# A change to a kernel

A Trainium2 kernel in raw Bass. Each change is traced through the code before it is run; then its result is given, and at the end why.

## The inputs

From the reference program:

~~~python
kernel_name = 'mk_conv_seq_d2_conv_nchw256_r2_9fb0ec'
_drawn_inputs = setup_inputs
def setup_inputs(seed: int=0):
    np.random.seed(seed)
    _w = jnp.asarray
    def _rec_inputs():
        import jax
        import jax.numpy as jnp
        _gk = jax.random.key(seed)
        x = 7.22e-05 + 1 * jax.random.normal(jax.random.fold_in(_gk, 1), (8, 128, 32, 32), jnp.float32)
        return x
    x = _rec_inputs()
    def _L0_conv_setup():
        import jax, jax.numpy as jnp
        import numpy as np
        C = 128
        C_BAR = C // 8
        key = jax.random.key(seed)
        ks = jax.random.split(key, 8)
        B, H, W = (8, 32, 32)
        s = lambda fan_in: 1.0 / np.sqrt(fan_in)
        x = jax.random.normal(ks[0], (B, C, H, W), dtype=jnp.float32)
        Wf = jax.random.normal(ks[1], (C_BAR, C), dtype=jnp.float32) * s(C)
        bf = jax.random.normal(ks[2], (C_BAR,), dtype=jnp.float32) * 0.01
        Wg = jax.random.normal(ks[3], (C_BAR, C), dtype=jnp.float32) * s(C)
        bg = jax.random.normal(ks[4], (C_BAR,), dtype=jnp.float32) * 0.01
        Wh = jax.random.normal(ks[5], (C, C), dtype=jnp.float32) * s(C)
        bh = jax.random.normal(ks[6], (C,), dtype=jnp.float32) * 0.01
        gamma = jnp.full((1,), 0.5, dtype=jnp.float32)
        return {'x': x, 'Wf': Wf, 'bf': bf, 'Wg': Wg, 'bg': bg, 'Wh': Wh, 'bh': bh, 'gamma': gamma}
    _L0_conv_all = _L0_conv_setup()
    _L0_conv_in = {k: v for k, v in _L0_conv_all.items() if k in ('Wf', 'bf', 'Wg', 'bg', 'Wh', 'bh', 'gamma')}
    del _L0_conv_all
    def _L1_conv_setup():
        import jax, jax.numpy as jnp
        import numpy as np
        NUM_GROUPS = 32
        NUM_FEATURES = 128
        EPS = 1e-05
        key = jax.random.key(seed)
        x = jax.random.normal(key, (32, NUM_FEATURES, 32, 32), dtype=jnp.float32)
        gamma = jnp.ones((NUM_FEATURES,), jnp.float32)
        beta = jnp.zeros((NUM_FEATURES,), jnp.float32)
        return {'x': x, 'gamma': gamma, 'beta': beta}
    _L1_conv_all = _L1_conv_setup()
    _L1_conv_in = {k: v for k, v in _L1_conv_all.items() if k in ('gamma', 'beta')}
    del _L1_conv_all
    return {'x': x, 'L0_conv_Wf': _L0_conv_in['Wf'], 'L0_conv_bf': _L0_conv_in['bf'], 'L0_conv_Wg': _L0_conv_in['Wg'], 'L0_conv_bg': _L0_conv_in['bg'], 'L0_conv_Wh': _L0_conv_in['Wh'], 'L0_conv_bh': _L0_conv_in['bh'], 'L0_conv_gamma': _L0_conv_in['gamma'], 'L1_conv_gamma': _L1_conv_in['gamma'], 'L1_conv_beta': _L1_conv_in['beta']}
def setup_inputs(seed=0):
    import zlib
    import numpy as np
    out = dict(_drawn_inputs(seed))
    spreads = {'L1_conv_gamma': (1.0, 0.2), 'L1_conv_beta': (0.0, 0.1)}
    factors = {'L0_conv_bf': 5.102, 'L0_conv_bg': 8.0, 'L0_conv_bh': 3.777}
    for name, (base, spread) in spreads.items():
        noise = np.random.default_rng([zlib.crc32(name.encode()), seed]).standard_normal(out[name].shape)
        drawn = base * np.exp(spread * noise) if base else spread * noise
        out[name] = jnp.asarray(drawn.astype(out[name].dtype))
    for name, factor in factors.items():
        out[name] = (out[name] * factor).astype(out[name].dtype)
    return out
~~~

## The kernel

This version passes the check below. Lines that stand in the diff are not repeated here, as marked.

~~~python
from contextlib import ExitStack
import numpy as np
import concourse.bass as bass
# ... lines 4 to 9 stand in the diff
AX_X = mybir.AxisListType.X
P = 128
BANK = 512
E_SLOTS = 4
# ... lines 14 to 22 stand in the diff
    KP = 4 * 16
    assert C == P and B % 2 == 0 and T % E_SLOTS == 0
    with ExitStack() as ctx:
        def sb(name, shape, dt=F32):
            return ctx.enter_context(nc.sbuf_tensor(name, shape, dt))
        def ps(name, shape):
            return ctx.enter_context(nc.psum_tensor(name, shape, F32))
        def sem(name):
            return ctx.enter_context(nc.semaphore(name))
        x_all = sb("x_all", [P, B, N])
# ... lines 33 to 39 stand in the diff
        g_parts = [sb(f"g_parts{i}", [P, N], F32R) for i in range(2)]
        values = [sb(f"values{i}", [P, T, P]) for i in range(2)]
        probs = [sb(f"probs{i}", [P, N]) for i in range(E_SLOTS)]
        vnorm = [sb(f"vnorm{i}", [P, P]) for i in range(E_SLOTS)]
        nmax = sb("nmax", [P, T])
# ... lines 45 to 52 stand in the diff
        mhalf = sb("mhalf", [P, B])
        cos = sb("cos", [P, P])
        nabs = sb("nabs", [P, P])
        top = sb("top", [P, 8])
        top_at = sb("top_at", [P, 8], U32)
        top_f = sb("top_f", [P, 8])
        member = [sb(f"member{i}", [P, P]) for i in range(PARTNERS)]
        memberT = sb("memberT", [P, P])
        mom = sb("mom", [P, 2 * B])
        msq = sb("msq", [P, B])
        var = sb("var", [P, B])
        inv = sb("inv", [P, B])
        scl = sb("scl", [P, B])
        msc = sb("msc", [P, B])
        shf = sb("shf", [P, B])
# ... lines 68 to 77 stand in the diff
        fg_ready = sem("fg_ready")
        v_proj = sem("v_proj")
        v_ready = sem("v_ready")
        scores = sem("scores")
        max_ready = sem("max_ready")
        exp_done = sem("exp_done")
        rinv_ready = sem("rinv_ready")
# ... lines 85 to 97 stand in the diff
        memberT_ready = sem("memberT_ready")
        mom_made = sem("mom_made")
        var_ready = sem("var_ready")
        inv_ready = sem("inv_ready")
        shift_ready = sem("shift_ready")
        v_out = sem("v_out")
        a_out = sem("a_out")
# ... lines 105 to 144 stand in the diff
                nc.gpsimd.tensor_tensor(rnorm[:, b:b + 1], nsq[:, b:b + 1], mhalf[:, 0:1],
                                        ALU.pow).then_inc(rnorm_ready, 1)
            pool.wait_ge(var_ready, 1)
# ... lines 148 to 159 stand in the diff
                    act.wait_ge(probs_used, g + 1 - E_SLOTS)
# ... lines 161 to 204 stand in the diff
                act.wait_ge(a_out, n + 1)
                act.dma_start(out[b], y_all[:, b, :]).then_inc(stored, 16)
        @block.vector
        def _(dve):
            def row_max(g, t):
                dve.wait_ge(scores, g + 1)
                nc.vector.reduce_max(nmax[:, t % T:t % T + 1], s_ps[t % 2][:, :], AX_X,
                                     negate=True).then_inc(max_ready, 1)
            def normalise_values(g, t, par, fresh=False):
                dve.wait_ge(exp_done, g + 1)
                nc.vector.reciprocal(rinv[:, t:t + 1], rsum[:, t:t + 1]).then_inc(rinv_ready, 1)
                dve.wait_ge(rinv_ready, g + 1)
                if not fresh:
# ... lines 218 to 296 stand in the diff
            step(nc.vector.tensor_copy(top_f[:, :], top_at[:, :]))
            for k in range(PARTNERS):
                step(nc.vector.scalar_tensor_tensor(member[k][:, :], wd[:, IOTA:IOTA + P], top_f[:, k + 1:k + 2],
                                                    ident if k == 0 else member[k - 1][:, :],
                                                    ALU.is_equal, ALU.add))
            dve.wait_ge(member_T, 1)
            nc.vector.tensor_copy(memberT[:, :], w_ps[:, 0:P]).then_inc(memberT_ready, 1)
            dve.wait_ge(mom_made, 1)
            step(nc.vector.tensor_scalar(mom[:, :], o_ps[:, 0:2 * B], 1.0 / ((PARTNERS + 1) * N), None, ALU.mult))
            step(nc.vector.tensor_tensor(msq[:, :], mom[:, 0:B], mom[:, 0:B], ALU.mult))
# ... lines 307 to 333 stand in the diff
                for h in halves:
                    last = nc.tensor.matmul(s_ps[t % 2][:, h], f_parts[par][:, t * P:(t + 1) * P],
                                            g_parts[par][:, h], start=True, stop=True)
                last.then_inc(scores, 1)
            def attend(g, t):
                pe.wait_ge(vn_ready, g + 1)
                for h in halves:
# ... lines 341 to 406 stand in the diff
def kernel(x, L0_conv_Wf, L0_conv_bf, L0_conv_Wg, L0_conv_bg, L0_conv_Wh, L0_conv_bh, L0_conv_gamma,
           L1_conv_gamma, L1_conv_beta):
    import concourse.bacc as bacc
    from concourse.bass_utils import run_bass_kernel_spmd
    f32 = np.float32
    a = {k: np.asarray(v) for k, v in locals().items() if k.startswith(("x", "L"))}
    B, C, Hh, Ww = a["x"].shape
    CB = a["L0_conv_Wf"].shape[0]
    wide = np.zeros((P, WIDE), f32)
    wide[:, WFG:WFG + P] = np.concatenate([a["L0_conv_Wf"].T] * 4 + [a["L0_conv_Wg"].T] * 4, axis=1)
    wide[:, WHT:WHT + P] = a["L0_conv_Wh"].T
# ... lines 418 to 431 stand in the diff
    build(nc, *args)
    r = run_bass_kernel_spmd(nc, [arrays], core_ids=[0])
    return r.results[0]["out_dram"].reshape(B, C, Hh, Ww)
~~~

## The check

Each version is built for the chip and then run in the instruction-level simulator with its race detector on. The run must end, and the outputs must be finite and agree with the reference within bounds. A version can fail by a data race, a semaphore race, a deadlock, NaN or inf, wrong values, a read of memory that it has not written, or a refusal by the build. The simulator fills memory that was never written with NaN and refuses most reads of bytes that still belong to an earlier tile.

## Change 1, to the kernel above

~~~diff
--- before.py
+++ after.py
@@ -4,6 +4,7 @@
 from concourse import mybir
 F32 = mybir.dt.float32
 F32R = mybir.dt.float32r
+BF16 = mybir.dt.bfloat16
 U32 = mybir.dt.uint32
 ALU = mybir.AluOpType
 ACT = mybir.ActivationFunctionType
@@ -14,9 +15,10 @@
 PARTNERS = 3
 NORM_FLOOR = 1e-12
 GN_EPS = 1e-5
-WFG, WHT, BH, IDENT, IOTA, WIDE = 0, 128, 256, 384, 512, 640
-C_BFG, C_NMASK, C_GAMMA, C_GNG, C_GNB, COLS = 0, 1, 2, 3, 4, 5
-def build(nc, x, wide, cols, out):
+WARM_UPS = 8
+WFG, BFG, NMASK, GAMMA, GNG, GNB, WHT = 0, 128, 129, 130, 131, 132, 133
+BH, IDENT, IOTA, WIDE = WHT + 128, WHT + 256, WHT + 384, WHT + 512
+def build(nc, x, wide, out):
     B, C, N = x.shape
     T = N // P
     H = N // BANK
@@ -33,7 +35,7 @@
         y_all = sb("y_all", [P, B, N])
         x_cur = sb("x_cur", [P, N])
         wd = sb("wd", [P, WIDE])
-        cl = sb("cl", [P, COLS])
+        warm = sb("warm", [P, BANK], BF16)
         fg32 = sb("fg32", [P, N])
         fg_neg = sb("fg_neg", [P, N], F32R)
         f_parts = [sb(f"f_parts{i}", [P, N], F32R) for i in range(2)]
@@ -45,8 +47,10 @@
         rsum = sb("rsum", [P, T])
         rinv = sb("rinv", [P, T])
         squares = sb("squares", [P, N])
-        y_n = sb("y_n", [P, N])
-        y_nT = sb("y_nT", [P, T, P])
+        y_cur = sb("y_cur", [P, N])
+        yT = sb("yT", [P, T, P])
+        gram_rows = sb("gram_rows", [P, P])
+        last_halves = sb("last_halves", [P, 2, H])
         stats = sb("stats", [P, 2 * B])
         nsq = sb("nsq", [P, B])
         rnorm = sb("rnorm", [P, B])
@@ -68,10 +72,14 @@
         s_ps = [ps(f"s_ps{i}", [P, N]) for i in range(2)]
         o_ps = ps("o_ps", [P, N])
         w_ps = ps("w_ps", [P, N])
+        head_in = [sem("head_in0"), sem("head_in1")]
         x_in = [sem("x_in0"), sem("x_in1")]
+        wfg_in = sem("wfg_in")
         const_in = sem("const_in")
         cur_in = sem("cur_in")
-        set_up = sem("set_up")
+        warm_set = sem("warm_set")
+        halves_set = sem("halves_set")
+        zeros_set = sem("zeros_set")
         fg_proj = sem("fg_proj")
         fg_copied = sem("fg_copied")
         neg_ready = sem("neg_ready")
@@ -85,13 +93,17 @@
         vn_ready = sem("vn_ready")
         probs_used = sem("probs_used")
         y_ready = sem("y_ready")
+        y_kept = sem("y_kept")
         sq_ready = sem("sq_ready")
+        sums_ready = sem("sums_ready")
         nsq_ready = sem("nsq_ready")
         rnorm_ready = sem("rnorm_ready")
-        yn_ready = sem("yn_ready")
         yT_made = sem("yT_made")
         yT_ready = sem("yT_ready")
+        yT_second = sem("yT_second")
         gram_made = sem("gram_made")
+        gram_scaled = sem("gram_scaled")
+        gram_turned = sem("gram_turned")
         gram_added = sem("gram_added")
         tail = sem("tail")
         member_T = sem("member_T")
@@ -105,40 +117,52 @@
         stored = sem("stored")
         ident = wd[:, IDENT:IDENT + P]
         halves = [slice(h * BANK, (h + 1) * BANK) for h in range(H)]
+        TH = T // H
+        L = B - 1
         ACT_IMAGES = [b for b in range(B) if b % 3 == 2]
         VEC_IMAGES = [b for b in range(B) if b % 3 != 2]
+        def image(stack, b):
+            return stack[:, bass.ds(b, 1), :].rearrange("p a n -> p (a n)")
+        def run_stages(engine, stage):
+            stage(0, 0, first=True, previous=False, turn=False)
+            stage(1, 1, turn=False)
+            with engine.Fori(0, B // 2 - 2) as i:
+                stage(2 * i + 2, 0, x_count=16 * i + 32)
+                stage(2 * i + 3, 1, x_count=16 * i + 32)
+            stage(B - 2, 0, load_ahead=False, x_count=8 * B)
+            stage(B - 1, 1, project=False)
         block = ctx.enter_context(nc.Block())
         @block.sync
         def _(sp):
             def load(b, par):
                 sp.dma_start(x_all[:, b, :], x[b]).then_inc(x_in[par], 16)
-            def stage(b, par, load_ahead=True, first=False):
-                sp.wait_ge(v_proj, b + 1)
-                sp.wait_ge(x_in[1 - par], 16 * ((b + 1 - (1 - par)) // 2 + 1) if first else 8 * (b + 1 - (1 - par)) + 16)
-                sp.dma_start(x_cur[:, :], x_all[:, b + 1, :]).then_inc(cur_in, 16)
-                if load_ahead:
-                    load(b + 2, par)
-            sp.dma_start(x_cur[:, :], x[0]).then_inc(cur_in, 16)
-            sp.dma_start(cl[:, :], cols).then_inc(const_in, 16)
-            load(0, 0)
+            def stage(b, par, first=False, previous=True, turn=True, project=True, load_ahead=True, x_count=16):
+                if project:
+                    sp.wait_ge(v_proj, b + 1)
+                    sp.wait_ge(x_in[1 - par], x_count)
+                    sp.dma_start(x_cur[:, :], x_all[:, b + 1, :]).then_inc(cur_in, 16)
+                    if load_ahead:
+                        load(b + 2, par)
+                if previous:
+                    sp.wait_ge(y_ready, b)
+                    sp.dma_start(y_all[:, b - 1, :], y_cur[:, :]).then_inc(y_kept, 16)
+            for h in range(H):
+                sp.dma_start(x_all[:, 0, halves[h]], x[0][:, halves[h]]).then_inc(head_in[h], 16)
             load(1, 1)
-            sp.wait_ge(x_in[0], 16)
-            stage(0, 0, first=True)
-            with sp.Fori(0, B // 2 - 2) as i:
-                for k in range(2):
-                    stage(2 * i + 1 + k, 1 - k)
-            stage(B - 3, 1)
-            stage(B - 2, 0, load_ahead=False)
+            run_stages(sp, stage)
             for n, b in enumerate(VEC_IMAGES):
                 sp.wait_ge(v_out, n + 1)
                 sp.dma_start(out[b], y_all[:, b, :]).then_inc(stored, 16)
             sp.wait_ge(stored, 16 * B)
         @block.gpsimd
         def _(pool):
-            nc.gpsimd.memset(mhalf[:, :], -0.5).then_inc(set_up, 1)
-            pool.wait_ge(set_up, 5)
+            nc.gpsimd.memset(mhalf[:, :], -0.5).then_inc(halves_set, 1)
+            pool.wait_ge(halves_set, 1)
             for b in range(B):
-                pool.wait_ge(sq_ready, b + 1)
+                if b < L:
+                    pool.wait_ge(sq_ready, b + 1)
+                else:
+                    pool.wait_ge(sums_ready, 1)
                 nc.gpsimd.tensor_scalar(nsq[:, b:b + 1], stats[:, b + B:b + B + 1], NORM_FLOOR ** 2, None,
                                         ALU.max).then_inc(nsq_ready, 1)
                 pool.wait_ge(nsq_ready, b + 1)
@@ -148,12 +172,11 @@
             nc.gpsimd.tensor_tensor(inv[:, :], var[:, :], mhalf[:, :], ALU.pow).then_inc(inv_ready, 1)
         @block.scalar
         def _(act):
-            act.dma_start(wd[:, :], wide).then_inc(const_in, 16)
-            def copy_fg(b):
-                act.wait_ge(fg_proj, b + 1)
-                act.wait_ge(fg_ready, 2 * b)
-                nc.scalar.activation(fg32[:, :], w_ps[:, :], ACT.Identity,
-                                     bias=cl[:, C_BFG:C_BFG + 1]).then_inc(fg_copied, 1)
+            act.dma_start(wd[:, 0:WHT], wide[:, 0:WHT]).then_inc(wfg_in, 16)
+            act.dma_start(wd[:, WHT:WIDE], wide[:, WHT:WIDE]).then_inc(const_in, 16)
+            def copy_fg(columns):
+                nc.scalar.activation(fg32[:, columns], w_ps[:, columns], ACT.Identity,
+                                     bias=wd[:, BFG:BFG + 1]).then_inc(fg_copied, 1)
             def exp(g, t, fresh=False):
                 act.wait_ge(max_ready, g + 1)
                 if not fresh:
@@ -161,44 +184,41 @@
                 nc.scalar.activation(probs[t % E_SLOTS][:, :], s_ps[t % 2][:, :], ACT.Exp,
                                      bias=nmax[:, t % T:t % T + 1],
                                      accum_out=rsum[:, t % T:t % T + 1]).then_inc(exp_done, 1)
-            def square(b):
-                act.wait_ge(y_ready, b + 1)
-                nc.scalar.activation(squares[:, :], y_all[:, bass.ds(b, 1), :].rearrange("p a n -> p (a n)"),
-                                     ACT.Square, accum_out=stats[:, bass.ds(b + B, 1)]).then_inc(sq_ready, 1)
-            def normalise(b):
-                act.wait_ge(rnorm_ready, b + 1)
-                nc.scalar.activation(y_n[:, :], y_all[:, bass.ds(b, 1), :].rearrange("p a n -> p (a n)"),
-                                     ACT.Copy, scale=rnorm[:, bass.ds(b, 1)]).then_inc(yn_ready, 1)
-            def copy_yT(b):
-                act.wait_ge(yT_made, b + 1)
-                act.wait_ge(gram_added, b + 1)
-                nc.scalar.activation(y_nT[:, :, :].rearrange("p t c -> p (t c)"), w_ps[:, :],
-                                     ACT.Copy).then_inc(yT_ready, 1)
-            def stage(b, project=True, previous=True, first=False):
+            def stage(b, par, first=False, previous=True, turn=True, project=True, load_ahead=True, x_count=16):
                 for t in range(T):
                     if project or t + 2 < T:
                         exp(b * T + t + 2, t + 2, fresh=first and t + 2 < E_SLOTS)
                     if t == 0 and previous:
-                        square(b - 1)
+                        act.wait_ge(y_ready, b)
+                        nc.scalar.activation(squares[:, :], y_cur[:, :], ACT.Square,
+                                             accum_out=stats[:, bass.ds(b - 1 + B, 1)]).then_inc(sq_ready, 1)
                     if t == 1 and project:
-                        copy_fg(b + 1)
-                    if t == 1 and previous:
-                        normalise(b - 1)
+                        act.wait_ge(fg_proj, b + 1 + H)
+                        act.wait_ge(fg_ready, 2 * b + H + 2)
+                        copy_fg(slice(0, N))
                     if t == 3 and previous:
-                        copy_yT(b - 1)
-            act.wait_ge(const_in, 32)
-            copy_fg(0)
+                        act.wait_ge(yT_made, b)
+                        nc.scalar.activation(yT[:, :, :].rearrange("p t c -> p (t c)"), w_ps[:, :],
+                                             ACT.Copy).then_inc(yT_ready, 1)
+            act.wait_ge(wfg_in, 16)
+            for h in range(H):
+                act.wait_ge(fg_proj, h + 1)
+                copy_fg(halves[h])
             exp(0, 0, fresh=True)
             exp(1, 1, fresh=True)
-            stage(0, previous=False, first=True)
-            with act.Fori(0, B // 2 - 1) as i:
-                for k in range(2):
-                    stage(2 * i + 1 + k)
-            stage(B - 1, project=False)
-            square(B - 1)
-            normalise(B - 1)
-            copy_yT(B - 1)
+            run_stages(act, stage)
+            act.wait_ge(y_ready, L + 1)
+            nc.scalar.activation(squares[:, halves[0]], y_all[:, L, halves[0]], ACT.Square,
+                                 accum_out=last_halves[:, 1, 0:1]).then_inc(sq_ready, 1)
+            act.wait_ge(yT_made, L + 1)
+            act.wait_ge(gram_made, L)
+            nc.scalar.activation(yT[:, 0:TH, :].rearrange("p t c -> p (t c)"), s_ps[0][:, halves[0]],
+                                 ACT.Copy).then_inc(yT_ready, 1)
+            act.wait_ge(y_ready, L + 2)
+            nc.scalar.activation(squares[:, halves[1]], y_all[:, L, halves[1]], ACT.Square,
+                                 accum_out=last_halves[:, 1, 1:2]).then_inc(sq_ready, 1)
             act.wait_ge(shift_ready, 1)
+            act.wait_ge(y_kept, 16 * L)
             for n, b in enumerate(ACT_IMAGES):
                 nc.scalar.activation(y_all[:, b, :], y_all[:, b, :], ACT.Identity, bias=shf[:, b:b + 1],
                                      scale=scl[:, b:b + 1]).then_inc(a_out, 1)
@@ -218,79 +238,96 @@
                     dve.wait_ge(probs_used, g + 1 - E_SLOTS)
                 nc.vector.tensor_scalar(vnorm[t % E_SLOTS][:, :], values[par][:, t, :], rinv[:, t:t + 1], None,
                                         ALU.mult).then_inc(vn_ready, 1)
-            def split_fg(b, par):
-                dve.wait_ge(fg_copied, b + 1)
-                nc.vector.tensor_scalar(fg_neg[:, :], fg32[:, :], cl[:, C_NMASK:C_NMASK + 1], None,
+            def high_parts(columns):
+                nc.vector.tensor_scalar(fg_neg[:, columns], fg32[:, columns], wd[:, NMASK:NMASK + 1], None,
                                         ALU.mult).then_inc(neg_ready, 1)
-            def parts_g(b, par):
-                dve.wait_ge(neg_ready, b + 1)
-                nc.vector.tensor_tensor(g_parts[par][0:KP, :], fg32[KP:P, :], fg_neg[KP:P, :].bitcast(F32),
+            def parts(to, rows, columns):
+                nc.vector.tensor_tensor(to[0:KP, columns], fg32[rows, columns], fg_neg[rows, columns].bitcast(F32),
                                         ALU.add).then_inc(fg_ready, 1)
-            def parts_f(b, par):
-                nc.vector.tensor_tensor(f_parts[par][0:KP, :], fg32[0:KP, :], fg_neg[0:KP, :].bitcast(F32),
-                                        ALU.add).then_inc(fg_ready, 1)
+            f_rows, g_rows = slice(0, KP), slice(KP, P)
             def add_value_bias(b, par):
                 dve.wait_ge(v_proj, b + 1)
                 bias = wd[:, BH:BH + P].rearrange("p (a c) -> p a c", a=1).to_broadcast([P, T, P])
                 nc.vector.tensor_tensor(values[par][:, :, :], w_ps[:, :].rearrange("p (t c) -> p t c", c=P),
                                         bias, ALU.add).then_inc(v_ready, 1)
-            def residual(b):
+            def residual(b, first):
                 dve.wait_ge(probs_used, T * (b + 1))
-                nc.vector.scalar_tensor_tensor(y_all[:, bass.ds(b, 1), :].rearrange("p a n -> p (a n)"), o_ps[:, :],
-                                               cl[:, C_GAMMA:C_GAMMA + 1],
-                                               x_all[:, bass.ds(b, 1), :].rearrange("p a n -> p (a n)"),
+                if not first:
+                    dve.wait_ge(y_kept, 16 * b)
+                    dve.wait_ge(sq_ready, b)
+                    dve.wait_ge(yT_made, b)
+                nc.vector.scalar_tensor_tensor(y_cur[:, :], o_ps[:, :], wd[:, GAMMA:GAMMA + 1], image(x_all, b),
                                                ALU.mult, ALU.add,
                                                accum_out=stats[:, bass.ds(b, 1)]).then_inc(y_ready, 1)
-            def add_gram(b):
+            def scale_gram(b, product):
                 dve.wait_ge(gram_made, b + 1)
+                dve.wait_ge(rnorm_ready, b + 1)
+                nc.vector.tensor_scalar(gram_rows[:, :], product, rnorm[:, bass.ds(b, 1)], 1.0 / B,
+                                        ALU.mult, ALU.mult).then_inc(gram_scaled, 1)
+            def add_gram(b, turned):
+                dve.wait_ge(gram_turned, b + 1)
                 dve.wait_ge(gram_added, b + 1)
-                nc.vector.tensor_tensor(cos[:, :], w_ps[:, 0:P], cos[:, :], ALU.add).then_inc(gram_added, 1)
-            def stage(b, par, project=True, previous=True, first=False, gram=True):
+                nc.vector.scalar_tensor_tensor(cos[:, :], turned, rnorm[:, bass.ds(b, 1)], cos[:, :],
+                                               ALU.mult, ALU.add).then_inc(gram_added, 1)
+            def stage(b, par, first=False, previous=True, turn=True, project=True, load_ahead=True, x_count=16):
                 for t in range(T):
                     normalise_values(b * T + t, t, par, fresh=first and t < E_SLOTS)
                     if t == 0 and previous:
-                        residual(b - 1)
+                        residual(b - 1, first=not turn)
+                    if t == 0 and turn:
+                        scale_gram(b - 2, w_ps[:, 0:P])
                     if project or t + 2 < T:
                         row_max(b * T + t + 2, t + 2)
-                    if t == 1 and gram:
-                        add_gram(b - 2)
+                    if t == 1 and turn:
+                        add_gram(b - 2, w_ps[:, BANK:BANK + P])
                     if project:
                         if t == 2:
-                            split_fg(b + 1, 1 - par)
-                            parts_g(b + 1, 1 - par)
+                            dve.wait_ge(fg_copied, b + 1 + H)
+                            high_parts(slice(0, N))
+                            dve.wait_ge(neg_ready, b + 1 + H)
+                            parts(g_parts[1 - par], g_rows, slice(0, N))
                         if t == 3:
-                            parts_f(b + 1, 1 - par)
+                            parts(f_parts[1 - par], f_rows, slice(0, N))
                         if t == 6:
                             add_value_bias(b + 1, 1 - par)
+            nc.vector.memset(warm[:, :], 0.0).then_inc(warm_set, 1)
             for i in range(2):
-                nc.vector.memset(f_parts[i][KP:P, :].bitcast(F32), 0.0).then_inc(set_up, 1)
-                nc.vector.memset(g_parts[i][KP:P, :].bitcast(F32), 0.0).then_inc(set_up, 1)
+                nc.vector.memset(f_parts[i][KP:P, :].bitcast(F32), 0.0).then_inc(zeros_set, 1)
+                nc.vector.memset(g_parts[i][KP:P, :].bitcast(F32), 0.0).then_inc(zeros_set, 1)
             nc.vector.memset(cos[:, :], 0.0).then_inc(gram_added, 1)
-            dve.wait_ge(set_up, 5)
-            dve.wait_ge(const_in, 32)
-            split_fg(0, 0)
-            parts_g(0, 0)
-            parts_f(0, 0)
-            add_value_bias(0, 0)
+            dve.wait_ge(wfg_in, 16)
+            for h in range(H):
+                dve.wait_ge(fg_copied, h + 1)
+                high_parts(halves[h])
+                dve.wait_ge(neg_ready, h + 1)
+                parts(g_parts[0], g_rows, halves[h])
+            parts(f_parts[0], f_rows, slice(0, 2 * P))
+            parts(f_parts[0], f_rows, slice(2 * P, N))
             row_max(0, 0)
             row_max(1, 1)
-            stage(0, 0, previous=False, first=True, gram=False)
-            stage(1, 1, gram=False)
-            with dve.Fori(0, B // 2 - 2) as i:
-                for k in range(2):
-                    stage(2 * i + 2 + k, k)
-            stage(B - 2, 0)
-            stage(B - 1, 1, project=False)
-            residual(B - 1)
-            add_gram(B - 2)
-            add_gram(B - 1)
+            dve.wait_ge(const_in, 16)
+            add_value_bias(0, 0)
+            run_stages(dve, stage)
+            dve.wait_ge(probs_used, T * B)
+            for h in range(H):
+                nc.vector.scalar_tensor_tensor(y_all[:, L, halves[h]], o_ps[:, halves[h]], wd[:, GAMMA:GAMMA + 1],
+                                               x_all[:, L, halves[h]], ALU.mult, ALU.add,
+                                               accum_out=last_halves[:, 0, h:h + 1]).then_inc(y_ready, 1)
+            scale_gram(L - 1, w_ps[:, 0:P])
+            dve.wait_ge(yT_made, L + 2)
+            nc.vector.tensor_copy(yT[:, TH:T, :].rearrange("p t c -> p (t c)"), s_ps[0][:, halves[1]]).then_inc(yT_second, 1)
+            add_gram(L - 1, w_ps[:, BANK:BANK + P])
+            dve.wait_ge(sq_ready, L + 2)
+            nc.vector.tensor_tensor(stats[:, :].rearrange("p (a b) -> p a b", a=2)[:, :, L:L + 1], last_halves[:, :, 0:1],
+                                    last_halves[:, :, 1:2], ALU.add).then_inc(sums_ready, 1)
+            scale_gram(L, s_ps[1][:, 0:P])
+            add_gram(L, s_ps[1][:, BANK:BANK + P])
             steps = [0]
             def step(instruction):
                 steps[0] += 1
                 instruction.then_inc(tail, 1)
                 dve.wait_ge(tail, steps[0])
             dve.wait_ge(gram_added, B + 1)
-            step(nc.vector.tensor_scalar(cos[:, :], cos[:, :], 1.0 / B, None, ALU.mult))
             step(nc.vector.scalar_tensor_tensor(nabs[:, :], cos[:, :], -1.0, cos[:, :], ALU.mult, ALU.min))
             step(nc.vector.max(top[:, :], nabs[:, :]))
             step(nc.vector.max_index(top_at[:, :], top[:, :], nabs[:, :]))
@@ -307,27 +344,23 @@
             nc.vector.scalar_tensor_tensor(var[:, :], mom[:, B:2 * B], GN_EPS, msq[:, :], ALU.add,
                                            ALU.subtract).then_inc(var_ready, 1)
             dve.wait_ge(inv_ready, 1)
-            step(nc.vector.tensor_scalar(scl[:, :], inv[:, :], cl[:, C_GNG:C_GNG + 1], None, ALU.mult))
+            step(nc.vector.tensor_scalar(scl[:, :], inv[:, :], wd[:, GNG:GNG + 1], None, ALU.mult))
             step(nc.vector.tensor_tensor(msc[:, :], mom[:, 0:B], scl[:, :], ALU.mult))
-            nc.vector.tensor_scalar(shf[:, :], msc[:, :], -1.0, cl[:, C_GNB:C_GNB + 1], ALU.mult,
+            nc.vector.tensor_scalar(shf[:, :], msc[:, :], -1.0, wd[:, GNB:GNB + 1], ALU.mult,
                                     ALU.add).then_inc(shift_ready, 1)
             dve.wait_ge(shift_ready, 1)
+            dve.wait_ge(y_kept, 16 * L)
             for b in VEC_IMAGES:
                 nc.vector.tensor_scalar(y_all[:, b, :], y_all[:, b, :], scl[:, b:b + 1], shf[:, b:b + 1],
                                         ALU.mult, ALU.add).then_inc(v_out, 1)
         @block.tensor
         def _(pe):
-            def project_fg(b, x_sem, x_count):
-                pe.wait_ge(x_sem, x_count)
-                for h in halves:
-                    last = nc.tensor.matmul(w_ps[:, h], wd[:, WFG:WFG + P],
-                                            x_all[:, bass.ds(b, 1), h].rearrange("p a n -> p (a n)"),
-                                            start=True, stop=True)
-                last.then_inc(fg_proj, 1)
-            def project_values(b):
-                pe.wait_ge(cur_in, 16 * (b + 1))
+            def project_fg(b, h):
+                return nc.tensor.matmul(w_ps[:, halves[h]], wd[:, WFG:WFG + P], image(x_all, b)[:, halves[h]],
+                                        start=True, stop=True)
+            def project_values(source):
                 for t in range(T):
-                    last = nc.tensor.matmul(w_ps[:, t * P:(t + 1) * P], x_cur[:, t * P:(t + 1) * P],
+                    last = nc.tensor.matmul(w_ps[:, t * P:(t + 1) * P], source[:, t * P:(t + 1) * P],
                                             wd[:, WHT:WHT + P], start=True, stop=True)
                 last.then_inc(v_proj, 1)
             def score(t, par):
@@ -341,66 +374,85 @@
                     last = nc.tensor.matmul(o_ps[:, h], vnorm[t % E_SLOTS][:, :], probs[t % E_SLOTS][:, h],
                                             start=(t == 0), stop=(t == T - 1))
                 last.then_inc(probs_used, 1)
-            def transpose_y(b):
-                pe.wait_ge(yn_ready, b + 1)
-                for t in range(T):
-                    last = nc.tensor.transpose(w_ps[:, t * P:(t + 1) * P], y_n[:, t * P:(t + 1) * P], ident)
+            def transposes(source, to, tiles):
+                for t in tiles:
+                    last = nc.tensor.transpose(to[:, t * P:(t + 1) * P], source[:, t * P:(t + 1) * P], ident)
                 last.then_inc(yT_made, 1)
-            def gram(b):
-                pe.wait_ge(yT_ready, b + 1)
-                for t in range(T):
-                    last = nc.tensor.matmul(w_ps[:, 0:P], y_nT[:, t, :], y_nT[:, t, :], start=(t == 0),
-                                            stop=(t == T - 1))
-                last.then_inc(gram_made, 1)
-            def stage(b, par, project=True, previous=True, x_count=None):
+            def turn_gram(b, to):
+                pe.wait_ge(gram_scaled, b + 1)
+                nc.tensor.transpose(to, gram_rows[:, :], ident).then_inc(gram_turned, 1)
+            def stage(b, par, first=False, previous=True, turn=True, project=True, load_ahead=True, x_count=16):
                 for t in range(T):
                     if project or t + 2 < T:
                         pe.wait_ge(exp_done, b * T + t + 1)
                         if t + 2 == T:
-                            pe.wait_ge(fg_ready, 2 * b + 4)
+                            pe.wait_ge(fg_ready, 2 * b + 4 + H)
+                        if first and t == 0:
+                            pe.wait_ge(fg_ready, 2 + H)
                         score((t + 2) % T, par if t + 2 < T else 1 - par)
                     if t == 0 and previous:
                         pe.wait_ge(y_ready, b)
                     attend(b * T + t, t)
+                    if t == 0 and turn:
+                        turn_gram(b - 2, w_ps[:, BANK:BANK + P])
                     if t == 1 and project:
-                        if previous:
+                        if first:
+                            pe.wait_ge(v_ready, 1)
+                        elif turn:
                             pe.wait_ge(gram_added, b)
-                        else:
-                            pe.wait_ge(v_ready, 1)
-                        project_fg(b + 1, x_in[1 - par], x_count)
+                        pe.wait_ge(x_in[1 - par], x_count)
+                        for h in range(H):
+                            last = project_fg(b + 1, h)
+                        last.then_inc(fg_proj, 1)
                     if t == 3 and previous:
                         if project:
-                            pe.wait_ge(fg_copied, b + 2)
+                            pe.wait_ge(fg_copied, b + 1 + H)
                         else:
                             pe.wait_ge(gram_added, b)
-                        transpose_y(b - 1)
+                        transposes(y_cur, w_ps, range(T))
                     if t == 5 and project:
                         if previous:
                             pe.wait_ge(yT_ready, b)
                         else:
-                            pe.wait_ge(fg_copied, 2)
-                        project_values(b + 1)
+                            pe.wait_ge(fg_copied, 1 + H)
+                        pe.wait_ge(cur_in, 16 * (b + 1))
+                        project_values(x_cur)
                 if previous:
                     if project:
                         pe.wait_ge(v_ready, b + 2)
-                    gram(b - 1)
-            pe.wait_ge(const_in, 32)
-            project_fg(0, x_in[0], 16)
-            pe.wait_ge(set_up, 5)
-            pe.wait_ge(fg_copied, 1)
-            project_values(0)
-            pe.wait_ge(fg_ready, 2)
+                    pe.wait_ge(yT_ready, b)
+                    for t in range(T):
+                        last = nc.tensor.matmul(w_ps[:, 0:P], yT[:, t, :], yT[:, t, :], start=(t == 0),
+                                                stop=(t == T - 1))
+                    last.then_inc(gram_made, 1)
+            pe.wait_ge(warm_set, 1)
+            for _ in range(WARM_UPS):
+                nc.tensor.matmul(o_ps[:, halves[0]], warm[:, 0:P], warm[:, :], start=True, stop=True)
+            pe.wait_ge(wfg_in, 16)
+            for h in range(H):
+                pe.wait_ge(head_in[h], 16)
+                project_fg(0, h).then_inc(fg_proj, 1)
+            pe.wait_ge(zeros_set, 4)
+            pe.wait_ge(fg_copied, H)
+            pe.wait_ge(const_in, 16)
+            project_values(x_all[:, 0, :])
+            pe.wait_ge(fg_ready, 1 + H)
             score(0, 0)
             score(1, 0)
-            stage(0, 0, previous=False, x_count=16)
-            with pe.Fori(0, B // 2 - 1) as i:
-                stage(2 * i + 1, 1, x_count=16 * i + 32)
-                stage(2 * i + 2, 0, x_count=16 * i + 32)
-            stage(B - 1, 1, project=False)
-            pe.wait_ge(gram_added, B)
-            transpose_y(B - 1)
-            gram(B - 1)
-            pe.wait_ge(tail, 5 + PARTNERS)
+            run_stages(pe, stage)
+            for h in range(H):
+                pe.wait_ge(y_ready, L + 1 + h)
+                transposes(y_all[:, L, :], s_ps[0], range(h * TH, (h + 1) * TH))
+                if h == 0:
+                    turn_gram(L - 1, w_ps[:, BANK:BANK + P])
+            for h in range(H):
+                pe.wait_ge(*((yT_ready, L + 1), (yT_second, 1))[h])
+                for t in range(h * TH, (h + 1) * TH):
+                    last = nc.tensor.matmul(s_ps[1][:, 0:P], yT[:, t, :], yT[:, t, :], start=(t == 0),
+                                            stop=(t == T - 1))
+            last.then_inc(gram_made, 1)
+            turn_gram(L, s_ps[1][:, BANK:BANK + P])
+            pe.wait_ge(tail, 4 + PARTNERS)
             nc.tensor.transpose(w_ps[:, 0:P], member[PARTNERS - 1][:, :], ident).then_inc(member_T, 1)
             pe.wait_ge(memberT_ready, 1)
             nc.tensor.matmul(o_ps[:, 0:2 * B], memberT[:, :], stats[:, :], start=True, stop=True).then_inc(mom_made, 1)
@@ -418,14 +470,13 @@
     wide[:, BH:BH + P] = a["L0_conv_bh"][None, :]
     wide[:, IDENT:IDENT + P] = np.eye(P, dtype=f32)
     wide[:, IOTA:IOTA + P] = np.arange(P, dtype=f32)[None, :]
-    cols = np.zeros((P, COLS), f32)
-    cols[:, C_BFG] = np.concatenate([a["L0_conv_bf"]] * 4 + [a["L0_conv_bg"]] * 4)
+    wide[:, BFG] = np.concatenate([a["L0_conv_bf"]] * 4 + [a["L0_conv_bg"]] * 4)
     low = np.repeat(np.array([0, 1, 0, 1, 0, 0, 1, 1], f32), CB)
-    cols[:, C_NMASK] = np.where(low > 0, f32(-1), f32(0))
-    cols[:, C_GAMMA] = a["L0_conv_gamma"][0]
-    cols[:, C_GNG] = a["L1_conv_gamma"]
-    cols[:, C_GNB] = a["L1_conv_beta"]
-    arrays = {"x_dram": np.ascontiguousarray(a["x"].reshape(B, C, Hh * Ww)), "wide_dram": wide, "cols_dram": cols}
+    wide[:, NMASK] = np.where(low > 0, f32(-1), f32(0))
+    wide[:, GAMMA] = a["L0_conv_gamma"][0]
+    wide[:, GNG] = a["L1_conv_gamma"]
+    wide[:, GNB] = a["L1_conv_beta"]
+    arrays = {"x_dram": np.ascontiguousarray(a["x"].reshape(B, C, Hh * Ww)), "wide_dram": wide}
     nc = bacc.Bacc("TRN2", target_bir_lowering=False, num_devices=1)
     args = [nc.dram_tensor(k, v.shape, F32, kind="ExternalInput").ap() for k, v in arrays.items()]
     args.append(nc.dram_tensor("out_dram", (B, C, Hh * Ww), F32, kind="ExternalOutput").ap())
~~~

### Trace

1. The hunks in order, with B=8, N=1024, T=8, H=2, L=7:
 - Constants: the `cols` input is dropped. BFG..GNB become columns 128..132 of `wd`, WHT=133, WIDE=645.
 - Buffers: adds `warm`, `y_cur`, `yT`, `gram_rows`, `last_halves`; drops `cl`, `y_n`, `y_nT`.
 - Semaphores: adds head_in, wfg_in, warm_set, halves_set, zeros_set, y_kept, sums_ready, yT_second, gram_scaled, gram_turned.
 - `run_stages`: one stage schedule shared by four engines.
 - SP: x[0] arrives in halves, and `y_cur` is moved to `y_all`.
 - Pool: waits halves_set, and sums_ready for the last image.
 - ACT: half-wise first copy, squares from `y_cur`, yT copy, split ending.
 - DVE: half-wise split, residual to `y_cur`, gram scaled after the product, split ending.
 - PE: warm-ups, raw-y transposes, `turn_gram`, ending in s_ps[0] and s_ps[1].
 - Host: columns written into `wide`.

2. Constants. ACT loads `wd[:, 0:WHT]` (columns 0..132) on wfg_in and 133..644 on const_in. Readers of WFG, BFG, NMASK and GAMMA on PE, ACT and DVE each wait wfg_in 16. WHT, `ident`, BH and IOTA readers wait const_in 16, now one DMA. The host fills every column before use and `build(nc, x, wide, out)` takes three arrays. Closed.

3. Loads. Does x_count still match with image 0 off x_in[0]? x_in[1] counts images 1,3,5,7 and x_in[0] counts 2,4,6. Stage 0 needs image 1: 16. Stage 1 needs image 2: 16, the default. Loop i=0: stage 2 needs image 3 at 32, stage 3 needs image 4 at 32. i=1: stages 4 and 5 need images 5 and 6 at 48. Stage 6 needs image 7: 8*8=64. Before each new load on a semaphore, SP has waited for the earlier one there: stage 1 loads image 3 after stage 0 waited x_in[1] 16. That honours the Trainium skill's DMA warning about two in-flight DMAs sharing a semaphore.

4. x_cur. Image 0 values now come from `x_all[:, 0, :]`, after both head_in waits. Stage 0 puts image 1 in x_cur after v_proj 1, and PE waits cur_in 16. Stage 6: cur_in 112, seven DMAs. Each DMA waits v_proj b+1, which itself needed cur_in 16*b. Closed.

5. Start. fg_proj 1 and 2 release ACT's halves, each half of `w_ps` being its own bank, so PE in bank 1 and ACT in bank 0 do not meet. fg_copied reaches 2, neg_ready 2, fg_ready 4 (two g halves, f 0:256, f 256:1024). PE waits `1 + H` = 3 before scores 0 and 1, which read f columns 0:256 and all of g. It waits 4 before score 2. Zero rows are covered by zeros_set 4.

6. Does `normalise_values(0)` read values before the bias add, now that row_max precedes it? `reciprocal` is issued after the add and rinv_ready 1 is waited before the read. The Trainium skill calls the VectorE queue strict FIFO and says a semaphore or an intervening DVE op removes the stale read; here there are both. Closed.

7. Steady counts. Stage b: fg_proj b+1+H (stage 0: 3), fg_copied and neg_ready likewise. ACT's overwrite of fg32 waits fg_ready 2b+4: 4 at b=0, matching step 5. PE at t=6 waits 2b+6: 6 after stage 0's two parts. Stage 6 wants 18 = 4+14. Closed.

8. w_ps in stage 1. Here `first` and `turn` are both false, so nothing at t=1 guards `project_fg(2)`. Last user: DVE's `add_value_bias(1)`. PE waited y_ready 1 at t=0, and `residual(0)` follows that add on DVE in order, so the add is complete. Then: ACT copies fg, PE waits fg_copied 4 and transposes, ACT copies yT (yT_ready 1), PE projects values, DVE adds (v_ready 3), PE waits it and makes gram 0 in bank 0 (gram_made 1).

9. Stage 2. DVE: residual(1), then scale_gram(0) on gram_made 1 and rnorm_ready 1, giving gram_scaled 1. PE has already scored t=2, waited y_ready 2, attended, and then turns into `w_ps[:, BANK:BANK + P]`, bank 1, whose values reader was closed by v_ready 3. DVE's row_max needs only the issued score. At t=1 add_gram waits gram_turned 1 and gram_added 1, producing 2, which PE waits before project_fg(3). No cycle. Row scaling, turning and row scaling give r_i r_j G_ij / B for symmetric G, so the dropped final `1.0 / B` is accounted for.

10. y_cur. residual(b) waits y_kept 16b, sq_ready b and yT_made b. For b=1 these cover the SP copy, ACT square and PE transpose of image 0; for b=6 they are 96, 6 and 6. `first=not turn` skips them only at stage 1, when y_cur has never been used. SP's copy for image 0 needs only v_proj 2, x_in[0] 16 and y_ready 1, so it does not wait on stage 2. yT is overwritten by ACT after yT_made b, issued by PE behind the preceding gram in program order.

11. Stage 7. add_gram(5) makes gram_added 7; PE waits 7 before transposing image 6. yT_ready 7, gram_made 7. Sixteen-step y_kept totals 112 = 16*L, waited by both ACT and DVE before in-place normalisation.

12. Ending. DVE writes `y_all[:, L, halves[h]]`, y_ready 8 and 9. PE transposes half 0 to s_ps[0] bank 0, yT_made 8, then waits gram_scaled 7. DVE's scale_gram(6) needs gram_made 7 and rnorm_ready 7, both from earlier work, so it arrives. PE transposes half 1 to the other bank, yT_made 9. ACT reads bank 0 after 8 and gram_made 7; DVE reads bank 1 after 9. s_ps was last read by exp and row_max, covered by vn_ready 64 requiring exp_done 64.

13. Could DVE read `last_halves` early? sq_ready 9 comes after ACT's wait on y_ready 9, so both sums and both squares exist. Operands are [128,2,1], written to stats columns 7 and 15. sums_ready 1 releases Pool, rnorm_ready 8. PE waits yT_ready 8 and yT_second 1, accumulates eight tiles in s_ps[1] bank 0 with one start, gram_made 8. The turn goes to bank 1; gram_turned 8; gram_added 9 = B+1. gram_rows is rewritten only after add_gram(6) saw gram_turned 7.

14. Tail. One step is removed: nabs, max, max_index, top_f are 4, plus 3 members = 7 = `4 + PARTNERS`. Closed.

15. Warm-ups write zeros to o_ps bank 0 after warm_set; attend later starts anew with `start=(t == 0)`. `warm` is bf16 on both sides and [128,512] wide, one bank. New PSUM readers are only ACT and DVE, each with one PSUM tensor. `rnorm[:, bass.ds(b, 1)]` as a DVE scalar is a [P,1] fp32 pointer; the Trainium skill does not say more about a register-held one, so a small build doubt remains.

16. Weighing: no fault was found. The riskiest new access is residual's rewrite of the single `y_cur` while SP, ACT and PE read it, closed by `dve.wait_ge(y_kept, 16 * b)` and its two neighbours. The residual risk is the register-addressed scalar and rounding in the partner choice. The forecast is a pass.

Verdict before the run: it passes the check (chance of passing: 88 in 100).

### Result

The version passed the check.

## Why change 1 passed

A near version failed with a semaphore race:

~~~text
SemaphoreRace: DVE (I-1029) increments semaphore 129:yT_ready from 8 to 9 and is not ordered after PE (I-1684)'s wait for it >= 8, which can be met by Activation (I-469) (incremented it to 8) and also by this update: on hardware the wait may pass after either.
~~~

From that version to this one:

~~~diff
--- before.py
+++ after.py
@@ -101,4 +101,5 @@
         yT_made = sem("yT_made")
         yT_ready = sem("yT_ready")
+        yT_second = sem("yT_second")
         gram_made = sem("gram_made")
         gram_scaled = sem("gram_scaled")
@@ -315,5 +316,5 @@
             scale_gram(L - 1, w_ps[:, 0:P])
             dve.wait_ge(yT_made, L + 2)
-            nc.vector.tensor_copy(yT[:, TH:T, :].rearrange("p t c -> p (t c)"), s_ps[0][:, halves[1]]).then_inc(yT_ready, 1)
+            nc.vector.tensor_copy(yT[:, TH:T, :].rearrange("p t c -> p (t c)"), s_ps[0][:, halves[1]]).then_inc(yT_second, 1)
             add_gram(L - 1, w_ps[:, BANK:BANK + P])
             dve.wait_ge(sq_ready, L + 2)
@@ -446,5 +447,5 @@
                     turn_gram(L - 1, w_ps[:, BANK:BANK + P])
             for h in range(H):
-                pe.wait_ge(yT_ready, L + 1 + h)
+                pe.wait_ge(*((yT_ready, L + 1), (yT_second, 1))[h])
                 for t in range(h * TH, (h + 1) * TH):
                     last = nc.tensor.matmul(s_ps[1][:, 0:P], yT[:, t, :], yT[:, t, :], start=(t == 0),
~~~

The place that could most easily have broken is the split ending, where two engines fill the two halves of `yT`. ACT copies half 0 after `act.wait_ge(yT_made, L + 1)`, which is 8, and `act.wait_ge(gram_made, L)`. DVE copies half 1 after `dve.wait_ge(yT_made, L + 2)`, which is 9. PE issues both transpose groups without waiting for ACT's copy, so nothing orders the two copies.

In the near version both added to `yT_ready`, which stood at 7 after the earlier images. The message names DVE's update from 8 to 9 as unordered after PE's wait for at least 8, a wait that ACT's update or DVE's can meet. If DVE's came first, PE would start the last Gram product on the half `yT[:, 0:TH, :]` that ACT had not yet copied (not run).

Here DVE's copy ends in `.then_inc(yT_second, 1)`, and PE waits `*((yT_ready, L + 1), (yT_second, 1))[h]`. So `yT_ready` is incremented by ACT alone and reaches 8 only through ACT's half-0 copy, and `yT_second` has one increment, from DVE. The rule is the message's: a wait must not be one that can also be met by an increment from another engine that is ordered neither after the wait nor after the increments it counts. The simulator's pass settles nothing about the chip.

The trace in hindsight. Steps 12 and 13 decided it: they give each half its producer and have PE wait for `yT_ready` 8 and `yT_second` 1. Step 13 states those counts but does not ask what one shared semaphore would allow. Step 16 ranks the rewrite of `y_cur` as riskiest instead. That rewrite is indeed closed by the `y_kept`, `sq_ready` and `yT_made` waits, but the near run broke at `yT_ready`. The pass settles step 15's doubt for the build and the simulator: the scalar `rnorm[:, bass.ds(b, 1)]` was accepted. It also settles step 16's doubt about rounding in the partner choice, for the inputs checked.

To carry over. When a change splits one copy between two engines, check whether both increment the semaphore that the consumer waits on. If nothing orders the two increments, a count that only one of them is needed to reach does not say which half is ready, and a semaphore for each producer does.
